# A change to a kernel

A Trainium2 kernel in Tile for eight cores. Each change is traced through the code before it is run; then its result is given, and at the end why.

## The inputs

From the reference program:

~~~python
kernel_name = 'mk_cond_resid_d1_seqx_r4_55f2ae'
~~~

The reference program's inputs, by name, type and shape, before any split over the cores:

~~~text
x: bfloat16 [128, 64, 256]
cond_256: bfloat16 [128, 64]
L0_cond_Wq: bfloat16 [256, 256]
L0_cond_Wk: bfloat16 [256, 256]
L0_cond_Wv: bfloat16 [256, 256]
L0_cond_Wo: bfloat16 [256, 256]
L0_cond_g1w: bfloat16 [256, 64]
L0_cond_g1b: bfloat16 [256]
L0_cond_b1w: bfloat16 [256, 64]
L0_cond_b1b: bfloat16 [256]
L0_cond_g2w: bfloat16 [256, 64]
L0_cond_g2b: bfloat16 [256]
L0_cond_b2w: bfloat16 [256, 64]
L0_cond_b2b: bfloat16 [256]
L0_cond_gate_w: bfloat16 [1024, 256]
L0_cond_hid_w: bfloat16 [1024, 256]
L0_cond_out_w: bfloat16 [256, 1024]
~~~

## The kernel

This version passes the check below. Parts that the changes do not touch are left out, as marked.

~~~python
from contextlib import ExitStack
import concourse.bass as bass
from concourse import mybir
from concourse.libnrt import PhysicalAddress
from concourse.kernels.custom_comms.operand import get_peer_info
from concourse.libnrt import logical_to_physical_core_id
BF = mybir.dt.bfloat16
F32 = mybir.dt.float32
ACT = mybir.ActivationFunctionType
ALU = mybir.AluOpType
AX = mybir.AxisListType
ALL = ("core_a", "core_b", "hbm")
EPS = 1e-6
P = "L0_cond_"
def input_shard_spec():
    return {
        "x": (ALL, None, None),
        "cond_256": (ALL, None),
        P + "gate_w": (ALL, None),
        P + "hid_w": (ALL, None),
        P + "out_w": (None, ALL),
    }
def kernel(tc, ins, outs):
# ... lines 24 to 26 left out
    NH = 2
# ... lines 28 to 32 left out
    ):
        stack.enter_context(tc.manual_schedule())
        x_sb = cp.tile([128, 8, 256], BF, name="x_sb")
        xv = x[:, :, :].rearrange("b l d -> (b l) d").rearrange("(i p) d -> p i d", p=128)
        wsb = {}
        for n in ("Wq", "Wk", "Wv", "Wo"):
            wsb[n] = cp.tile([128, 2, 256], BF, name="sb" + n)
        gw_sb = cp.tile([128, 4, 2, 64], BF, name="gw_sb")
        gwT = cp.tile([65, 4, 256], BF, name="gwT")
        t_sb = cp.tile([16, 64], BF, name="t_sb")
        tT = cp.tile([65, 16], BF, name="tT")
        fsb = cp.tile([128, 768], BF, name="fsb")
        def wview(n):
            return ins[P + n][:, :].rearrange("(o p) d -> p o d", p=128)
        def bias_load(eng, i, n):
            eng.dma_start(out=gwT[64:65, i, :], in_=ins[P + n + "b"][:].rearrange("(o d) -> o d", o=1))
        nc.sync.dma_start(out=x_sb[:, 0:4, :], in_=xv[:, 0:4, :])
# ... lines 50 to 68 left out
        ident = cp.tile([128, 128], BF, name="ident")
# ... lines 70 to 73 left out
        par_e = cp.tile([128, 2, 64], F32, name="par_e")
# ... lines 75 to 84 left out
        sel = cp.tile([128, 8, 64], BF, name="sel")
        oh = cp.tile([128, 16, 64], BF, name="oh")
        def build_oh():
            nc.gpsimd.tensor_copy(out=oh[:], in_=ident[:, 0:16].unsqueeze(2).broadcast_to([128, 16, 64]))
        def build_sel():
            for j in range(4):
                s = slice(32 * j, 32 * j + 32)
                nc.gpsimd.tensor_copy(out=sel[s], in_=ident[s, 32 * j : 32 * j + 8].unsqueeze(2).broadcast_to([32, 8, 64]))
        warm = cp.tile([128, 512], BF, name="warm")
        nc.vector.memset(warm[:], 0.0)
        epsb = cp.tile([128, 1], F32, name="epsb")
        nc.vector.memset(epsb[:], EPS)
        mhalf = cp.tile([128, 4], F32, name="mhalf")
        nc.vector.memset(mhalf[:], -0.5)
        ones_bd = cp.tile([128, 32], BF, name="ones_bd")
# ... lines 100 to 103 left out
        mxs = [cp.tile([128, 4, 32], BF, name="mx%d" % i) for i in range(4)]
        for m in mxs:
            nc.vector.memset(m[:], 0.0)
        vbd = [cp.tile([128, 8, 8, 2, 16], BF, name="vbd%d" % h) for h in range(2)]
        nc.vector.memset(vbd[0][:], 0.0)
        pmask = cp.tile([128, 2], F32, name="pmask")
        nc.vector.reduce_sum(out=pmask[:], in_=par_e[:], axis=AX.X)
        banks = []
        def at(shape, dt, name):
            return ps.tile(shape, dt, name=name, tag="b%d" % banks.pop(0), bufs=1)
        gb = cp.tile([128, 4, 2, 16], BF, name="gb")
        cpss, gpss = {}, {}
        def cond_t(w0, n):
            cps = cpss[w0] = at([64, n, 256], BF, "cps")
            for w in range(w0, w0 + n):
                for oc in range(2):
                    nc.tensor.transpose(cps[:, w - w0, oc * 128 : oc * 128 + 128], gw_sb[:, w, oc, :], ident[:])
        def cond_tev(w0, n):
            nc.vector.tensor_copy(out=gwT[0:64, w0 : w0 + n, :], in_=cpss[w0][:])
        def cond_mm(w0, n):
            gps = gpss[w0] = at([128, n, 2, 16], F32, "gps")
            for w in range(w0, w0 + n):
                for dc in range(2):
                    nc.tensor.matmul(
                        gps[:, w - w0, dc, :], lhsT=gwT[:, w, dc * 128 : dc * 128 + 128], rhs=tT[:], start=True, stop=True
                    )
        def cond_ev(w0, n):
            nc.vector.tensor_copy(out=gb[:, w0 : w0 + n], in_=gpss[w0][:])
        wT = {n: cp.tile([128, 2, 256], BF, name="T" + n) for n in wsb}
        wpss = {}
        def weight_t(n):
            wps = wpss[n] = at([128, 2, 256], BF, "wps")
            for dc in range(2):
                for oc in range(2):
                    nc.tensor.transpose(wps[:, dc, oc * 128 : oc * 128 + 128], wsb[n][:, oc, dc * 128 : dc * 128 + 128], ident[:])
        def weight_ev(n, eng):
            wps = wpss[n]
            if n == "Wv":
                for dc in range(2):
                    nc.vector.tensor_copy(
                        out=wT[n][:, dc, :].rearrange("p (r k d) -> p r k d", r=2, k=8),
                        in_=wps[:, dc, :].rearrange("p (k r d) -> p r k d", r=2, k=8),
                    )
            elif eng == "a":
                nc.scalar.activation(out=wT[n][:], in_=wps[:], func=ACT.Copy)
            else:
                nc.vector.tensor_copy(out=wT[n][:], in_=wps[:])
        bq = cp.tile([128, 2, 16], F32, name="bq")
        bvT = cp.tile([128, 256], BF, name="bvT")
        nc.vector.memset(bvT[:], 0.0)
        bps = {}
        def bias_q_mm():
            p = bps["q"] = at([128, 2, 16], F32, "bqp")
            for c in range(2):
                for dc in range(2):
                    nc.tensor.matmul(
                        p[:, c, :], lhsT=wT["Wq"][:, dc, c * 128 : c * 128 + 128], rhs=gb[:, 1, dc, :], start=dc == 0, stop=dc == 1
                    )
        def bias_q_ev():
            nc.vector.tensor_copy(out=bq[:], in_=bps["q"][:])
        def bias_v_mm():
            p = bps["v"] = at([16, 256], F32, "bvp")
            for dc in range(2):
                nc.tensor.matmul(p[:], lhsT=gb[:, 1, dc, :], rhs=wT["Wv"][:, dc, :], start=dc == 0, stop=dc == 1)
        def bias_v_ev():
            nc.vector.tensor_copy(out=bvT[0:16], in_=bps["v"][:])
        chunks = [(0, 2), (2, 2), (4, 2), (6, 1), (7, 1)]
        ystage = [cp.tile([128, n, 256], BF, name="ystage%d" % i) for i, (_, n) in enumerate(chunks)]
        recvb = [cp.tile([128, 8, n, 256], BF, name="recvb%d" % i) for i, (_, n) in enumerate(chunks)]
        ov = out[:, :, :].rearrange("b l d -> (b l) d").rearrange("(r i p) d -> p r i d", p=128, i=8)
        gful = cp.tile([128, 4, 2, 1024], BF, name="gful")
        def spread(w, hf):
            for dc in range(2):
                nc.gpsimd.tensor_copy(
                    out=gful[:, w, dc, hf * 512 : hf * 512 + 512].rearrange("p (b l) -> p b l", l=64),
                    in_=gb[:, w, dc, hf * 8 : hf * 8 + 8].unsqueeze(2).broadcast_to([128, 8, 64]),
                )
        class Norm:
            def __init__(self, src, w, hf):
# ... lines 183 to 185 left out
                self.ss = cp.tile([128, 4], F32, name="ss" + t)
                self.ms = cp.tile([128, 4], F32, name="ms" + t)
                self.rs = cp.tile([128, 4], F32, name="rs" + t)
                self.xn = cp.tile([128, 4, 256], BF, name="xn" + t)
                self.hT = cp.tile([128, 2, 512], BF, name="hT" + t)
                self.sq = [cp.tile([128, 256], BF, name="sq%s%d" % (t, i)) for i in range(4)]
            def square(self, i, eng):
                if eng == "a":
                    nc.scalar.activation(
                        out=self.sq[i][:], in_=self.src[:, i, :], func=ACT.Square, accum_out=self.ss[:, i : i + 1]
                    )
                else:
                    nc.vector.tensor_tensor_reduce(
                        out=self.sq[i][:], in0=self.src[:, i, :], in1=self.src[:, i, :], scale=1.0, scalar=0.0,
                        op0=ALU.mult, op1=ALU.add, accum_out=self.ss[:, i : i + 1],
                    )
            def ln(self):
                nc.scalar.activation(out=self.ms[:], in_=self.ss[:], func=ACT.Ln, scale=1.0 / 256, bias=epsb[:, 0:1])
            def rsq(self):
                nc.scalar.activation(out=self.rs[:], in_=self.ms[:], func=ACT.Exp, scale=-0.5)
            def mean(self, q):
                s = slice(2 * q, 2 * q + 2)
                nc.vector.tensor_scalar(
                    out=self.ms[:, s], in0=self.ss[:, s], scalar1=1.0 / 256, scalar2=EPS, op0=ALU.mult, op1=ALU.add
                )
            def rpow(self, q, eng):
                s = slice(2 * q, 2 * q + 2)
                if eng == "g":
                    nc.gpsimd.tensor_tensor(out=self.rs[:, s], in0=self.ms[:, s], in1=mhalf[:, s], op=ALU.pow)
                else:
                    nc.scalar.activation(out=self.rs[:, s], in_=self.ms[:, s], func=ACT.Ln)
                    nc.scalar.activation(out=self.rs[:, s], in_=self.rs[:, s], func=ACT.Exp, scale=-0.5)
            def scale(self, q):
                for i in (2 * q, 2 * q + 1):
                    nc.vector.tensor_scalar(
                        out=self.xn[:, i, :], in0=self.src[:, i, :], scalar1=self.rs[:, i : i + 1], scalar2=None, op0=ALU.mult
                    )
            def transpose(self, q):
                if self.w == 0:
                    if q == 0:
                        self.tp = at([128, 2, 512], BF, "tp")
                    tp, off = self.tp, q * 256
                else:
                    tp, off = at([128, 2, 256], BF, "tpq"), 0
                    self.tp[q] = tp
                for i in range(2):
                    for dc in range(2):
                        nc.tensor.transpose(
                            tp[:, dc, off + i * 128 : off + i * 128 + 128],
                            self.xn[:, 2 * q + i, dc * 128 : dc * 128 + 128],
                            ident[:],
                        )
            def gain(self, dc):
                w, hf, tp, hT = self.w, self.hf, self.tp, self.hT
                if hf == 0:
                    nc.vector.tensor_tensor(
                        out=hT[:, dc].rearrange("p (b l) -> p b l", l=64),
                        in0=tp[:, dc].rearrange("p (b l) -> p b l", l=64),
                        in1=gb[:, w, dc, 0:8].unsqueeze(2).broadcast_to([128, 8, 64]),
                        op=ALU.mult,
                    )
                else:
                    nc.vector.tensor_tensor(out=hT[:, dc], in0=tp[:, dc], in1=gful[:, w, dc, 512:1024], op=ALU.mult)
            def shift(self, eng):
                e = nc.vector if eng == "v" else nc.gpsimd
                for dc in range(2):
                    e.tensor_tensor(
                        out=self.hT[:, dc], in0=self.hT[:, dc], in1=gful[:, 1, dc, self.hf * 512 : self.hf * 512 + 512], op=ALU.add
                    )
            def qgain(self, q):
                o = self.hf * 512 + q * 256
                for dc in range(2):
                    nc.vector.tensor_tensor(
                        out=self.hT[:, dc, q * 256 : q * 256 + 256], in0=self.tp[q][:, dc], in1=gful[:, 2, dc, o : o + 256], op=ALU.mult
                    )
            def qshift(self, q, eng):
                o = self.hf * 512 + q * 256
                e = nc.vector if eng == "v" else nc.gpsimd
                for dc in range(2):
                    h = self.hT[:, dc, q * 256 : q * 256 + 256]
                    e.tensor_tensor(out=h, in0=h, in1=gful[:, 3, dc, o : o + 256], op=ALU.add)
        qs, kms, oTs, x1s, x2s, h1s, h2s = {}, {}, {}, {}, {}, {}, {}
        kps, qps, vps = {}, {}, {}
        for hf in range(2):
            qs[hf] = cp.tile([128, 2, 512], BF, name="q_sb%d" % hf)
            kms[hf] = cp.tile([128, 2, 8, 2, 64], BF, name="km%d" % hf)
            oTs[hf] = cp.tile([128, 2, 512], BF, name="oT%d" % hf)
            x1s[hf] = cp.tile([128, 4, 256], BF, name="x1_%d" % hf)
        def k_mm(hf, c):
            hT = h1s[hf]
            kp = kps[hf, c] = at([128, 512], F32, "kp")
            for dc in range(2):
                nc.tensor.matmul(
                    kp[:], lhsT=wT["Wk"][:, dc, c * 128 : c * 128 + 128], rhs=hT[:, dc, :], start=dc == 0, stop=dc == 1
                )
        def q_mm(hf, c):
            qp = qps[hf, c] = at([128, 512], F32, "qp")
            for dc in range(2):
                nc.tensor.matmul(
                    qp[:], lhsT=wT["Wq"][:, dc, c * 128 : c * 128 + 128], rhs=h1s[hf][:, dc, :], start=dc == 0, stop=dc == 1
                )
        def k_ev(hf, c, r, eng="a"):
            out_ = kms[hf][:, c, :, r, :]
            in_ = kps[hf, c][:].rearrange("p (b m) -> p b m", m=64)
            if eng == "a":
                nc.scalar.activation(out=out_, in_=in_, func=ACT.Copy, scale=pmask[:, r : r + 1])
            else:
                nc.vector.tensor_scalar(out=out_, in0=in_, scalar1=pmask[:, r : r + 1], scalar2=None, op0=ALU.mult)
        def q_ev(hf, c, eng="v"):
            if True:
                if eng == "a":
                    nc.scalar.activation(out=qs[hf][:, c, :], in_=qps[hf, c][:], func=ACT.Copy)
                else:
                    nc.vector.tensor_copy(out=qs[hf][:, c, :], in_=qps[hf, c][:])
                return
            nc.vector.tensor_tensor(
                out=qs[hf][:, c, :].rearrange("p (b l) -> p b l", l=64),
                in0=qps[hf, c][:].rearrange("p (b l) -> p b l", l=64),
                in1=bq[:, c, hf * 8 : hf * 8 + 8].unsqueeze(2).broadcast_to([128, 8, 64]),
                op=ALU.add,
            )
        def v_mm(hf, g):
            hT = h1s[hf]
            vp = vps[hf, g] = at([128, 4, 128], F32, "vp")
            for b4 in range(4):
                b = g * 4 + b4
                last = 1
                for dc in range(last + 1):
                    for r in range(2):
                        nc.tensor.matmul(
                            vp[64 * r : 64 * r + 64, b4, :],
                            lhsT=hT[:, dc, b * 64 : b * 64 + 64] if dc < 2 else oh[:, hf * 8 + b, :],
                            rhs=wT["Wv"][:, dc, r * 128 : r * 128 + 128] if dc < 2 else bvT[:, r * 128 : r * 128 + 128],
                            start=dc == 0,
                            stop=dc == last,
                        )
        def v_ev(hf, g, r, eng):
            s = slice(64 * r, 64 * r + 64)
            out_ = vbd[hf][s, g * 4 : g * 4 + 4, :, r, :].rearrange("p b k d -> p (b k) d")
            in_ = vps[hf, g][s].rearrange("p b (k d) -> p (b k) d", d=16)
            if eng == "a":
                nc.scalar.activation(out=out_, in_=in_, func=ACT.Copy)
            else:
                nc.vector.tensor_copy(out=out_, in_=in_)
        units = [(hf, c) for hf in range(2) for c in range(2)]
        U = [dict() for _ in units]
        def sS(u):
            hf, c = units[u]
            q_sb, km = qs[hf], kms[hf]
            S = [at([128, 512], F32, "Sx%d" % j) for j in range(4)]
            for b in range(8):
                b2, bp = b // 2, b % 2
                for j in range(4):
                    r32 = slice(32 * j, 32 * j + 32)
                    nc.tensor.matmul(
                        S[j][64 * bp : 64 * bp + 64, b2 * 128 : b2 * 128 + 128],
                        lhsT=q_sb[r32, c, b * 64 : b * 64 + 64],
                        rhs=km[r32, c, b].rearrange("p r m -> p (r m)"),
                        start=True,
                        stop=True,
                        tile_position=(32 * j, 64 * bp),
                    )
            U[u]["S"] = S
        def sR(u, j):
            nc.vector.tensor_reduce(
                out=mxs[u][:, j, 0:8],
                in_=U[u]["S"][j][:].rearrange("p (a m) -> p a m", m=64),
                axis=AX.X,
                op=ALU.max,
                negate=True,
            )
        def sT(u):
            mps = U[u]["mps"] = at([128, 128], BF, "mps")
            nc.tensor.transpose(mps[:], mxs[u][:].rearrange("p a b -> p (a b)"), ident[:])
        def sM(u):
            mT = U[u]["mT"] = cp.tile([128, 128], BF, name="mT%d" % u)
            nc.vector.tensor_copy(out=mT[:], in_=U[u]["mps"][:])
        def sST(u):
# ... lines 364 to 366 left out
            ST = [at([128, 512], F32, "ST%d" % j) for j in range(4)]
# ... lines 368 to 390 left out
                    )
            U[u]["ST"] = ST
        def sE(u, j):
            PT = U[u]["PT", j] = wp.tile([128, 512], BF, name="PT", bufs=16)
            nc.scalar.activation(out=PT[:], in_=U[u]["ST"][j][:], func=ACT.Exp, scale=0.25)
        def sPV(u):
            hf, c = units[u]
            den = U[u]["den"] = at([128, 512], F32, "den")
            pv = U[u]["pv"] = at([128, 512], F32, "pv")
            for j in range(4):
                nc.tensor.matmul(
                    den[32 * j : 32 * j + 32, :],
                    lhsT=ones_bd[:],
                    rhs=U[u]["PT", j][:],
                    start=True,
                    stop=True,
                    tile_position=(0, 32 * j),
                )
            for b in range(8):
                for j in range(4):
                    nc.tensor.matmul(
                        pv[32 * j : 32 * j + 32, b * 64 : b * 64 + 64],
                        lhsT=vbd[hf][:, b, c * 4 + j].rearrange("p r d -> p (r d)"),
                        rhs=U[u]["PT", j][:, b * 64 : b * 64 + 64],
                        start=True,
                        stop=True,
                        tile_position=(0, 32 * j),
                    )
        def sLn(u):
            lden = U[u]["lden"] = wp.tile([128, 512], F32, name="lden", bufs=4)
            nc.scalar.activation(out=lden[:], in_=U[u]["den"][:], func=ACT.Ln)
        def sLe(u):
            rden = U[u]["rden"] = wp.tile([128, 512], F32, name="rden", bufs=4)
            nc.scalar.activation(out=rden[:], in_=U[u]["lden"][:], func=ACT.Exp, scale=-1.0)
        def sO(u):
            hf, c = units[u]
            nc.vector.tensor_tensor(out=oTs[hf][:, c, :], in0=U[u]["pv"][:], in1=U[u]["rden"][:], op=ALU.mult)
        aps = {}
        def o_mm(hf, i2):
            oT = oTs[hf]
            ap = aps[hf, i2] = at([128, 2, 256], F32, "ap")
            for i in range(2):
                t0 = (i2 * 2 + i) * 128
                for c in range(2):
                    nc.tensor.matmul(
                        ap[:, i, :], lhsT=oT[:, c, t0 : t0 + 128], rhs=wT["Wo"][:, c, :], start=c == 0, stop=c == 1
                    )
        def o_ev(hf, i2):
            xs = x_sb[:, hf * 4 : hf * 4 + 4, :]
            nc.vector.tensor_tensor(
                out=x1s[hf][:, i2 * 2 : i2 * 2 + 2, :], in0=aps[hf, i2][:], in1=xs[:, i2 * 2 : i2 * 2 + 2, :], op=ALU.add
            )
        for hf in range(2):
            x2s[hf] = cp.tile([128, 4, 256], F32, name="x2_%d" % hf)
        def resid(hf, q):
            s = slice(2 * q, 2 * q + 2)
            nc.gpsimd.tensor_tensor(
                out=x2s[hf][:, s], in0=x1s[hf][:, s], in1=x_sb[:, hf * 4 + 2 * q : hf * 4 + 2 * q + 2, :], op=ALU.add
            )
        aTs = {}
        ghs, sgs, yps = {}, {}, {}
        FF = [(0, 4), (4, 2), (6, 2)]
        for i, k_ in enumerate(FF):
            aTs[k_] = cp.tile([128, 8, k_[1] * 128], BF, name="aT%d" % i)
        def f_mm(key, hc):
            t0, n = key
            hf = t0 // 4
            ts = slice((t0 % 4) * 128, (t0 % 4 + n) * 128)
            g, h = at([128, 512], F32, "fg"), at([128, 512], F32, "fh")
            for k, o in ((0, g), (1, h)):
                for dc in range(2):
                    f0 = k * 256 + dc * 128
                    nc.tensor.matmul(
                        o[:, 0 : n * 128], lhsT=fw[:, hc, f0 : f0 + 128], rhs=h2s[hf][:, dc, ts], start=dc == 0, stop=dc == 1
                    )
            ghs[key, hc] = (g, h)
        def f_si(key, hc):
            n = key[1]
            g, h = ghs[key, hc]
            sg = sgs[key, hc] = wp.tile([128, n * 128], BF, name="sg%d" % n, bufs=4)
            nc.scalar.activation(out=sg[:], in_=g[:, 0 : n * 128], func=ACT.Silu)
        def f_mu(key, hc):
            n = key[1]
            g, h = ghs[key, hc]
            sg = sgs[key, hc]
            nc.vector.tensor_tensor(out=aTs[key][:, hc, :], in0=h[:, 0 : n * 128], in1=sg[:], op=ALU.mult)
        def outp(tile_i, p):
            key = [k_ for k_ in FF if k_[0] <= tile_i < k_[0] + k_[1]][0]
            i = tile_i - key[0]
            if p == 0:
                yps[tile_i] = at([128, 256], F32, "yp")
            for hc in (2 * p, 2 * p + 1):
                nc.tensor.matmul(
                    yps[tile_i][:],
                    lhsT=aTs[key][:, hc, i * 128 : i * 128 + 128],
                    rhs=fw[:, hc, 512:768],
                    start=hc == 0,
                    stop=hc == 7,
                )
        def out_ev(tile_i):
            k = [j for j, (c0, cn) in enumerate(chunks) if c0 <= tile_i < c0 + cn][0]
            yp = yps[tile_i]
            nc.vector.tensor_tensor(
                out=ystage[k][:, tile_i - chunks[k][0], :], in0=yp[:], in1=x2s[tile_i // 4][:, tile_i % 4, :], op=ALU.add
            )
# ... lines 496 to 524 left out
        n1 = [Norm(x_sb[:, 4 * h : 4 * h + 4, :], 0, h) for h in range(2)]
        n2 = [Norm(x1s[h][:], 2, h) for h in range(2)]
        for h in range(2):
            h1s[h], h2s[h] = n1[h].hT, n2[h].hT
        fw = cp.tile([128, 8, 768], BF, name="fw")
        mine = cp.tile([128, 768], BF, name="mine")
        fT = {}
        def warm_up():
            nc.tensor.matmul(wm[:], lhsT=warm[:, 0:128], rhs=warm[:], start=True, stop=True)
        def t_mm():
            tps[0] = at([64, 16], BF, "tps")
            nc.tensor.transpose(tps[0][:], t_sb[:], ident[0:16, 0:16])
        def t_ev():
            nc.vector.tensor_copy(out=tT[0:64, :], in_=tps[0][:])
        def fT_mm():
            fT[0] = at([128, 768], BF, "fT")
            for k in range(6):
                nc.tensor.transpose(fT[0][:, 128 * k : 128 * k + 128], fsb[:, 128 * k : 128 * k + 128], ident[:])
        def fT_ev():
            nc.vector.tensor_copy(out=mine[:], in_=fT[0][:])
        def zero_v(h):
            nc.gpsimd.memset(vbd[h][:].rearrange("p b c r d -> p (b c r d)").bitcast(F32), 0.0)
        warm_up()
        warm_up()
        zero_v(1)
        warm_up()
        warm_up()
        build_sel()
        warm_up()
        warm_up()
        n1[0].square(2, "v")
        n1[0].square(0, "a")
        n1[0].square(3, "v")
        banks[:] = [1]
        cond_t(0, 1)
        n1[0].square(1, "a")
        banks[:] = [2]
        t_mm()
        banks[:] = [3]
        weight_t("Wk")
        n1[0].ln()
        cond_tev(0, 1)
        t_ev()
        n1[0].rsq()
        banks[:] = [4]
        cond_mm(0, 1)
        n1[0].scale(0)
        weight_ev("Wk", "a")
        banks[:] = [5]
        cond_t(1, 1)
        banks[:] = [6]
        weight_t("Wq")
        cond_ev(0, 1)
        cond_tev(1, 1)
        spread(0, 1)
        n1[0].scale(1)
        banks[:] = [7]
        n1[0].transpose(0)
        weight_ev("Wq", "a")
        banks[:] = [1]
        cond_mm(1, 1)
        banks[:] = [2]
        weight_t("Wv")
        cond_ev(1, 1)
        n1[0].transpose(1)
        weight_ev("Wv", "v")
        warm_up()
        spread(1, 0)
        warm_up()
        n1[1].square(2, "a")
        n1[0].gain(0)
        warm_up()
        warm_up()
        n1[1].square(1, "a")
        n1[0].gain(1)
        banks[:] = [4]
        fT_mm()
        n1[1].square(3, "a")
        spread(1, 1)
        banks[:] = [3]
        weight_t("Wo")
        n1[1].square(0, "a")
        n1[0].shift("v")
        n1[1].ln()
        n1[1].rsq()
        fT_ev()
        banks[:] = [5]
        cond_t(2, 2)
        weight_ev("Wo", "a")
        banks[:] = [1]
        k_mm(0, 1)
        n1[1].scale(0)
        with tc.collective(replica_groups=[list(range(8))], shared_outs=[fw[:]], sems=1) as cc:
            (recv,) = cc.sems
            inc = cc.remote_dma_broadcast_einops(fw[:], mine[:], remote_sem=recv, repeat="R p f -> S p R f")
# ... lines 620 to 622 left out
                replica_groups=[list(range(8))], shared_outs=[r[:] for r in recvb], sems=len(chunks), alternate_barrier_sems=True
            )
        )
        banks[:] = [6]
        q_mm(0, 1)
        n1[1].scale(1)
        k_ev(0, 1, 0, "a")
        cond_tev(2, 2)
        banks[:] = [2]
        n1[1].transpose(0)
        q_ev(0, 1, "v")
        k_ev(0, 1, 1, "a")
        n1[1].transpose(1)
        banks[:] = [0]
        cond_mm(2, 2)
        banks[:] = [7]
        k_mm(0, 0)
        cond_ev(2, 2)
        n1[1].gain(0)
        spread(3, 1)
        banks[:] = [4, 3, 5, 1]
        sS(1)
        n1[1].gain(1)
        k_ev(0, 0, 0, "a")
        banks[:] = [6]
        q_mm(0, 0)
        sR(1, 2)
        k_ev(0, 0, 1, "a")
        banks[:] = [0]
        v_mm(0, 0)
        n1[1].shift("g")
        sR(1, 3)
        q_ev(0, 0, "a")
        banks[:] = [2]
        v_mm(0, 1)
        sR(1, 1)
        v_ev(0, 0, 0, "a")
        banks[:] = [5, 7, 1, 6]
        sS(0)
        sR(1, 0)
        v_ev(0, 1, 0, "a")
        v_ev(0, 1, 1, "a")
        sR(0, 1)
        banks[:] = [3]
        sT(1)
        spread(2, 1)
        v_ev(0, 0, 1, "a")
        banks[:] = [4]
        k_mm(1, 1)
        sM(1)
        sR(0, 2)
        banks[:] = [2, 7, 3, 0]
        sST(1)
        k_ev(1, 1, 0, "a")
        sR(0, 3)
        spread(2, 0)
        banks[:] = [1]
        q_mm(1, 1)
        sR(0, 0)
        sE(1, 2)
        banks[:] = [6]
        k_mm(1, 0)
        sE(1, 0)
        spread(3, 0)
        q_ev(1, 1, "v")
        sE(1, 1)
        banks[:] = [3]
        sT(0)
        banks[:] = [5]
        q_mm(1, 0)
        sM(0)
        k_ev(1, 0, 0, "v")
        sE(1, 3)
        banks[:] = [2, 1, 3, 7]
        sST(0)
        k_ev(1, 1, 1, "a")
        k_ev(1, 0, 1, "v")
        banks[:] = [0]
        v_mm(1, 1)
        sE(0, 0)
        banks[:] = [4, 6]
        sPV(1)
        sE(0, 1)
        v_ev(1, 1, 0, "v")
        sE(0, 3)
        banks[:] = [2]
        v_mm(1, 0)
        v_ev(1, 1, 1, "v")
        sLn(1)
        v_ev(1, 0, 0, "v")
        sLe(1)
        banks[:] = [1, 7, 0, 4]
        sS(3)
        sE(0, 2)
        sR(3, 0)
        v_ev(1, 0, 1, "a")
        sO(1)
        banks[:] = [3, 1]
        sPV(0)
        q_ev(1, 0, "a")
        sR(3, 3)
        sLn(0)
        sR(3, 1)
        banks[:] = [2, 6, 5, 4]
        sS(2)
        sLe(0)
        sR(3, 2)
        sO(0)
        banks[:] = [3]
        sT(3)
        sM(3)
        sR(2, 2)
        banks[:] = [7]
        o_mm(0, 0)
        banks[:] = [0]
        o_mm(0, 1)
        sR(2, 3)
        o_ev(0, 0)
        banks[:] = [1, 3, 5, 4]
        sST(3)
        sR(2, 0)
        n2[0].square(1, "a")
        resid(0, 0)
        n2[0].square(0, "a")
        sR(2, 1)
        sE(3, 1)
        n2[0].mean(0)
        o_ev(0, 1)
        banks[:] = [7]
        sT(2)
        n2[0].rpow(0, "g")
        sE(3, 2)
        sM(2)
        n2[0].square(2, "v")
        n2[0].square(3, "a")
        resid(0, 1)
        banks[:] = [2, 6, 3, 0]
        sST(2)
        n2[0].scale(0)
        sE(3, 0)
        n2[0].mean(1)
        sE(3, 3)
        banks[:] = [5]
        n2[0].transpose(0)
        n2[0].rpow(1, "g")
        sE(2, 3)
        banks[:] = [7, 1]
        sPV(3)
        sE(2, 2)
        n2[0].scale(1)
        sE(2, 1)
        n2[0].qgain(0)
        banks[:] = [4]
        n2[0].transpose(1)
        sE(2, 0)
        n2[0].qshift(0, "g")
        sLn(3)
        n2[0].qgain(1)
        banks[:] = [0, 3]
        sPV(2)
        n2[0].qshift(1, "v")
        sLe(3)
        sLn(2)
        banks[:] = [5, 6]
        f_mm(FF[0], 1)
        sO(3)
        sLe(2)
        banks[:] = [2, 7]
        f_mm(FF[0], 5)
        sO(2)
        banks[:] = [4, 0]
        f_mm(FF[0], 2)
        f_si(FF[0], 1)
        banks[:] = [1, 3]
        f_mm(FF[0], 4)
        f_si(FF[0], 5)
        f_mu(FF[0], 1)
        f_si(FF[0], 2)
        banks[:] = [5]
        o_mm(1, 1)
        f_mu(FF[0], 5)
        f_si(FF[0], 4)
        banks[:] = [2, 6]
        f_mm(FF[0], 0)
        o_ev(1, 1)
        f_mu(FF[0], 4)
        n2[1].square(2, "a")
        resid(1, 1)
        banks[:] = [4, 7]
        f_mm(FF[0], 6)
        n2[1].square(3, "a")
        f_mu(FF[0], 2)
        f_si(FF[0], 0)
        n2[1].mean(1)
        banks[:] = [1]
        o_mm(1, 0)
        n2[1].rpow(1, "g")
        f_si(FF[0], 6)
        f_mu(FF[0], 0)
        banks[:] = [5, 3]
        f_mm(FF[0], 3)
        n2[1].scale(1)
        f_mu(FF[0], 6)
        banks[:] = [0]
        n2[1].transpose(1)
        f_si(FF[0], 3)
        banks[:] = [2]
        outp(1, 0)
        n2[1].qgain(1)
        banks[:] = [4]
        outp(3, 0)
        banks[:] = [6]
        outp(2, 0)
        f_mu(FF[0], 3)
        n2[1].qshift(1, "g")
        banks[:] = [7]
        outp(0, 0)
        banks[:] = [5, 0]
        f_mm(FF[0], 7)
        o_ev(1, 0)
        n2[1].square(1, "v")
        resid(1, 0)
        outp(0, 1)
        n2[1].square(0, "v")
        f_si(FF[0], 7)
        outp(1, 1)
        n2[1].mean(0)
        banks[:] = [3, 1]
        f_mm(FF[2], 7)
        f_mu(FF[0], 7)
        n2[1].rpow(0, "g")
        outp(2, 1)
        f_si(FF[2], 7)
        outp(3, 1)
        outp(3, 2)
        f_mu(FF[2], 7)
        outp(3, 3)
        n2[1].scale(0)
        outp(1, 2)
        outp(1, 3)
        out_ev(3)
        banks[:] = [5]
        n2[1].transpose(0)
        out_ev(1)
        banks[:] = [0, 3]
        f_mm(FF[2], 5)
        n2[1].qgain(0)
        outp(0, 2)
        n2[1].qshift(0, "v")
        f_si(FF[2], 5)
        outp(0, 3)
        outp(2, 2)
        out_ev(0)
        gather(0, True)
        banks[:] = [1, 4]
        f_mm(FF[1], 3)
        f_mu(FF[2], 5)
        banks[:] = [2, 5]
        f_mm(FF[1], 7)
        f_si(FF[1], 3)
        banks[:] = [0, 7]
        f_mm(FF[1], 5)
        f_mu(FF[1], 3)
        f_si(FF[1], 7)
        banks[:] = [3, 1]
        f_mm(FF[1], 4)
        f_mu(FF[1], 7)
        f_si(FF[1], 5)
        banks[:] = [4, 2]
        f_mm(FF[1], 1)
        f_mu(FF[1], 5)
        f_si(FF[1], 4)
        banks[:] = [5, 0]
        f_mm(FF[2], 0)
        f_mu(FF[1], 4)
        f_si(FF[1], 1)
        banks[:] = [7, 3]
        f_mm(FF[1], 2)
        f_mu(FF[1], 1)
        f_si(FF[2], 0)
        banks[:] = [1, 4]
        f_mm(FF[1], 0)
        f_mu(FF[2], 0)
        f_si(FF[1], 2)
        banks[:] = [2, 5]
        f_mm(FF[1], 6)
        f_mu(FF[1], 2)
        f_si(FF[1], 0)
        outp(2, 3)
        f_mu(FF[1], 0)
        f_si(FF[1], 6)
        banks[:] = [0, 7]
        f_mm(FF[2], 3)
        out_ev(2)
        gather(1)
        banks[:] = [3]
        outp(5, 0)
        f_mu(FF[1], 6)
        f_si(FF[2], 3)
        outp(5, 1)
        outp(5, 2)
        f_mu(FF[2], 3)
        outp(5, 3)
        banks[:] = [1]
        outp(4, 0)
        out_ev(5)
        outp(4, 1)
        outp(4, 2)
        outp(4, 3)
        banks[:] = [4, 2]
        f_mm(FF[2], 2)
        out_ev(4)
        gather(2)
        banks[:] = [6, 5]
        f_mm(FF[2], 1)
        f_si(FF[2], 2)
        banks[:] = [0, 7]
        f_mm(FF[2], 4)
        f_mu(FF[2], 2)
        f_si(FF[2], 1)
        banks[:] = [3, 1]
        f_mm(FF[2], 6)
        f_mu(FF[2], 1)
        f_si(FF[2], 4)
        banks[:] = [4]
        outp(7, 0)
        f_mu(FF[2], 4)
        f_si(FF[2], 6)
        banks[:] = [2]
        outp(6, 0)
        outp(6, 1)
        f_mu(FF[2], 6)
        outp(6, 2)
        outp(6, 3)
        outp(7, 1)
        out_ev(6)
        gather(3)
        outp(7, 2)
        outp(7, 3)
        out_ev(7)
        gather(4)
~~~

## The check

Each version is built for the chip and then run in the instruction-level simulator with its race detector on. The run must end, and the outputs must be finite and agree with the reference within bounds. A version can fail by a data race, a semaphore race, a deadlock, NaN or inf, wrong values, a read of memory that it has not written, or a refusal by the build. The simulator fills memory that was never written with NaN and refuses most reads of bytes that still belong to an earlier tile. Tile gives a tile its slot at its first write; tiles of one tag take their slots in the order in which the code first writes them, while other ready work may be reordered; a deadlock over slots is found when the kernel is built. The race detector takes semaphore waits and drains, with what follows from them, as order. Queue order serves between TensorE's matmuls and transposes, except in the row-tile case below; on another engine it does not order a compute instruction's write after an earlier compute instruction's read, whatever the distance. It also counts as data races, when nothing orders them, two engines on one PSUM bank and 32-partition quadrant, reads included; two matmuls from different row tiles of one tiling mode into one bank and quadrant; and two Pool instructions in which different Q7 cores both read or both write the same 16 partitions, the cores being counted from each operand's start partition. A wait on an engine's compute instruction covers its earlier compute instructions. Most reads of SBUF or PSUM bytes last written under another tensor's name are refused, padding included.

## Change 1, to the kernel above

~~~diff
--- before.py
+++ after.py
@@ -215,9 +215,10 @@
                 else:
                     nc.scalar.activation(out=self.rs[:, s], in_=self.ms[:, s], func=ACT.Ln)
                     nc.scalar.activation(out=self.rs[:, s], in_=self.rs[:, s], func=ACT.Exp, scale=-0.5)
-            def scale(self, q):
+            def scale(self, q, eng):
+                e = nc.vector if eng == "v" else nc.gpsimd
                 for i in (2 * q, 2 * q + 1):
-                    nc.vector.tensor_scalar(
+                    e.tensor_scalar(
                         out=self.xn[:, i, :], in0=self.src[:, i, :], scalar1=self.rs[:, i : i + 1], scalar2=None, op0=ALU.mult
                     )
             def transpose(self, q):
@@ -284,6 +285,22 @@
                 nc.tensor.matmul(
                     qp[:], lhsT=wT["Wq"][:, dc, c * 128 : c * 128 + 128], rhs=h1s[hf][:, dc, :], start=dc == 0, stop=dc == 1
                 )
+        kfs = {}
+        def k_full(hf, c, eng):
+            kf = kfs[hf, c] = cp.tile([128, 512], BF, name="kf%d%d" % (hf, c))
+            if eng == "a":
+                nc.scalar.activation(out=kf[:], in_=kps[hf, c][:], func=ACT.Copy)
+            else:
+                nc.vector.tensor_copy(out=kf[:], in_=kps[hf, c][:])
+        def k_mask(hf, c, r, eng):
+            e = nc.vector if eng == "v" else nc.gpsimd
+            e.tensor_scalar(
+                out=kms[hf][:, c, :, r, :],
+                in0=kfs[hf, c][:].rearrange("p (b m) -> p b m", m=64),
+                scalar1=pmask[:, r : r + 1],
+                scalar2=None,
+                op0=ALU.mult,
+            )
         def k_ev(hf, c, r, eng="a"):
             out_ = kms[hf][:, c, :, r, :]
             in_ = kps[hf, c][:].rearrange("p (b m) -> p b m", m=64)
@@ -546,74 +563,79 @@
             nc.gpsimd.memset(vbd[h][:].rearrange("p b c r d -> p (b c r d)").bitcast(F32), 0.0)
         warm_up()
         warm_up()
-        zero_v(1)
-        warm_up()
-        warm_up()
         build_sel()
         warm_up()
         warm_up()
-        n1[0].square(2, "v")
-        n1[0].square(0, "a")
+        warm_up()
+        warm_up()
+        n1[0].square(0, "v")
+        n1[0].square(1, "a")
         n1[0].square(3, "v")
         banks[:] = [1]
         cond_t(0, 1)
-        n1[0].square(1, "a")
+        n1[0].square(2, "a")
         banks[:] = [2]
-        t_mm()
-        banks[:] = [3]
         weight_t("Wk")
+        zero_v(1)
         n1[0].ln()
         cond_tev(0, 1)
+        banks[:] = [3]
+        t_mm()
+        n1[0].rsq()
+        warm_up()
+        weight_ev("Wk", "v")
+        n1[0].scale(0, "g")
         t_ev()
-        n1[0].rsq()
         banks[:] = [4]
+        cond_t(1, 1)
+        n1[0].scale(1, "v")
+        banks[:] = [5]
         cond_mm(0, 1)
-        n1[0].scale(0)
-        weight_ev("Wk", "a")
-        banks[:] = [5]
-        cond_t(1, 1)
         banks[:] = [6]
         weight_t("Wq")
+        cond_tev(1, 1)
+        warm_up()
         cond_ev(0, 1)
-        cond_tev(1, 1)
+        weight_ev("Wq", "a")
+        banks[:] = [7]
+        weight_t("Wv")
         spread(0, 1)
-        n1[0].scale(1)
-        banks[:] = [7]
+        banks[:] = [1]
         n1[0].transpose(0)
-        weight_ev("Wq", "a")
-        banks[:] = [1]
+        weight_ev("Wv", "v")
+        banks[:] = [2]
         cond_mm(1, 1)
-        banks[:] = [2]
-        weight_t("Wv")
-        cond_ev(1, 1)
-        n1[0].transpose(1)
-        weight_ev("Wv", "v")
-        warm_up()
-        spread(1, 0)
         warm_up()
         n1[1].square(2, "a")
+        warm_up()
+        n1[1].square(1, "v")
+        n1[0].transpose(1)
+        cond_ev(1, 1)
+        n1[1].square(3, "a")
+        spread(1, 0)
         n1[0].gain(0)
-        warm_up()
-        warm_up()
-        n1[1].square(1, "a")
+        banks[:] = [3]
+        fT_mm()
+        n1[1].square(0, "a")
+        banks[:] = [4]
+        weight_t("Wo")
+        n1[1].ln()
         n1[0].gain(1)
-        banks[:] = [4]
-        fT_mm()
-        n1[1].square(3, "a")
-        spread(1, 1)
-        banks[:] = [3]
-        weight_t("Wo")
-        n1[1].square(0, "a")
-        n1[0].shift("v")
-        n1[1].ln()
         n1[1].rsq()
-        fT_ev()
+        weight_ev("Wo", "a")
+        n1[1].scale(0, "g")
+        n1[1].scale(1, "v")
         banks[:] = [5]
         cond_t(2, 2)
-        weight_ev("Wo", "a")
-        banks[:] = [1]
-        k_mm(0, 1)
-        n1[1].scale(0)
+        n1[0].shift("v")
+        spread(1, 1)
+        banks[:] = [6]
+        n1[1].transpose(0)
+        n1[1].transpose(1)
+        fT_ev()
+        banks[:] = [7]
+        q_mm(0, 1)
+        n1[1].gain(0)
         with tc.collective(replica_groups=[list(range(8))], shared_outs=[fw[:]], sems=1) as cc:
             (recv,) = cc.sems
             inc = cc.remote_dma_broadcast_einops(fw[:], mine[:], remote_sem=recv, repeat="R p f -> S p R f")
@@ -623,335 +645,334 @@
                 replica_groups=[list(range(8))], shared_outs=[r[:] for r in recvb], sems=len(chunks), alternate_barrier_sems=True
             )
         )
-        banks[:] = [6]
-        q_mm(0, 1)
-        n1[1].scale(1)
-        k_ev(0, 1, 0, "a")
+        banks[:] = [0]
+        k_mm(0, 1)
         cond_tev(2, 2)
+        q_ev(0, 1, "a")
+        n1[1].gain(1)
         banks[:] = [2]
-        n1[1].transpose(0)
-        q_ev(0, 1, "v")
-        k_ev(0, 1, 1, "a")
-        n1[1].transpose(1)
+        k_mm(0, 0)
+        k_full(0, 1, "v")
+        n1[1].shift("g")
+        banks[:] = [1]
+        v_mm(0, 0)
+        k_full(0, 0, "a")
+        k_mask(0, 1, 0, "v")
+        banks[:] = [4]
+        v_mm(0, 1)
+        k_mask(0, 1, 1, "v")
+        v_ev(0, 0, 0, "a")
+        k_mask(0, 0, 1, "v")
+        banks[:] = [3, 5, 6, 7]
+        sS(1)
+        v_ev(0, 1, 0, "a")
+        v_ev(0, 0, 1, "v")
         banks[:] = [0]
-        cond_mm(2, 2)
+        q_mm(0, 0)
+        v_ev(0, 1, 1, "a")
+        k_mask(0, 0, 0, "g")
+        sR(1, 2)
+        banks[:] = [2]
+        q_mm(1, 0)
+        q_ev(0, 0, "a")
+        sR(1, 1)
+        banks[:] = [1]
+        k_mm(1, 1)
+        q_ev(1, 0, "a")
+        sR(1, 3)
+        banks[:] = [4]
+        v_mm(1, 0)
+        k_full(1, 1, "a")
+        sR(1, 0)
+        banks[:] = [6, 0, 5, 2]
+        sS(0)
+        k_mask(1, 1, 1, "g")
+        v_ev(1, 0, 0, "a")
         banks[:] = [7]
-        k_mm(0, 0)
-        cond_ev(2, 2)
-        n1[1].gain(0)
-        spread(3, 1)
-        banks[:] = [4, 3, 5, 1]
-        sS(1)
-        n1[1].gain(1)
-        k_ev(0, 0, 0, "a")
-        banks[:] = [6]
-        q_mm(0, 0)
-        sR(1, 2)
-        k_ev(0, 0, 1, "a")
+        q_mm(1, 1)
+        sR(0, 1)
+        v_ev(1, 0, 1, "a")
+        banks[:] = [1]
+        sT(1)
+        banks[:] = [3]
+        k_mm(1, 0)
+        sR(0, 0)
+        q_ev(1, 1, "a")
         banks[:] = [0]
-        v_mm(0, 0)
-        n1[1].shift("g")
-        sR(1, 3)
-        q_ev(0, 0, "a")
-        banks[:] = [2]
-        v_mm(0, 1)
-        sR(1, 1)
-        v_ev(0, 0, 0, "a")
-        banks[:] = [5, 7, 1, 6]
-        sS(0)
-        sR(1, 0)
-        v_ev(0, 1, 0, "a")
-        v_ev(0, 1, 1, "a")
-        sR(0, 1)
-        banks[:] = [3]
-        sT(1)
-        spread(2, 1)
-        v_ev(0, 0, 1, "a")
-        banks[:] = [4]
-        k_mm(1, 1)
+        v_mm(1, 1)
         sM(1)
         sR(0, 2)
-        banks[:] = [2, 7, 3, 0]
+        banks[:] = [4, 7, 6, 1]
         sST(1)
-        k_ev(1, 1, 0, "a")
+        v_ev(1, 1, 0, "a")
         sR(0, 3)
+        banks[:] = [5]
+        cond_mm(2, 2)
+        v_ev(1, 1, 1, "v")
+        sE(1, 3)
+        banks[:] = [2]
+        sT(0)
+        sE(1, 1)
+        cond_ev(2, 2)
+        sM(0)
+        k_full(1, 0, "v")
         spread(2, 0)
-        banks[:] = [1]
-        q_mm(1, 1)
-        sR(0, 0)
         sE(1, 2)
+        banks[:] = [1, 0, 5, 2]
+        sST(0)
+        sE(1, 0)
+        k_mask(1, 1, 0, "v")
+        k_mask(1, 0, 1, "v")
+        sE(0, 1)
+        spread(3, 1)
+        banks[:] = [7, 6, 3, 4]
+        sS(3)
+        k_mask(1, 0, 0, "v")
+        sE(0, 0)
+        sR(3, 2)
+        sE(0, 2)
+        banks[:] = [0, 1]
+        sPV(1)
+        spread(2, 1)
+        sR(3, 0)
+        sE(0, 3)
+        sR(3, 3)
+        sLn(1)
+        banks[:] = [3, 5]
+        sPV(0)
+        spread(3, 0)
+        sR(3, 1)
+        sLe(1)
+        banks[:] = [2, 7, 0, 4]
+        sS(2)
+        sLn(0)
+        sO(1)
         banks[:] = [6]
-        k_mm(1, 0)
-        sE(1, 0)
-        spread(3, 0)
-        q_ev(1, 1, "v")
-        sE(1, 1)
-        banks[:] = [3]
-        sT(0)
-        banks[:] = [5]
-        q_mm(1, 0)
-        sM(0)
-        k_ev(1, 0, 0, "v")
-        sE(1, 3)
-        banks[:] = [2, 1, 3, 7]
-        sST(0)
-        k_ev(1, 1, 1, "a")
-        k_ev(1, 0, 1, "v")
-        banks[:] = [0]
-        v_mm(1, 1)
-        sE(0, 0)
-        banks[:] = [4, 6]
-        sPV(1)
-        sE(0, 1)
-        v_ev(1, 1, 0, "v")
-        sE(0, 3)
-        banks[:] = [2]
-        v_mm(1, 0)
-        v_ev(1, 1, 1, "v")
-        sLn(1)
-        v_ev(1, 0, 0, "v")
-        sLe(1)
-        banks[:] = [1, 7, 0, 4]
-        sS(3)
-        sE(0, 2)
-        sR(3, 0)
-        v_ev(1, 0, 1, "a")
-        sO(1)
-        banks[:] = [3, 1]
-        sPV(0)
-        q_ev(1, 0, "a")
-        sR(3, 3)
-        sLn(0)
-        sR(3, 1)
-        banks[:] = [2, 6, 5, 4]
-        sS(2)
+        sT(3)
         sLe(0)
-        sR(3, 2)
+        sR(2, 2)
+        sM(3)
         sO(0)
-        banks[:] = [3]
-        sT(3)
-        sM(3)
-        sR(2, 2)
-        banks[:] = [7]
-        o_mm(0, 0)
-        banks[:] = [0]
-        o_mm(0, 1)
-        sR(2, 3)
-        o_ev(0, 0)
-        banks[:] = [1, 3, 5, 4]
+        banks[:] = [3, 1, 0, 6]
         sST(3)
         sR(2, 0)
-        n2[0].square(1, "a")
-        resid(0, 0)
-        n2[0].square(0, "a")
+        banks[:] = [5]
+        o_mm(0, 1)
         sR(2, 1)
+        sE(3, 0)
+        sR(2, 3)
         sE(3, 1)
-        n2[0].mean(0)
+        banks[:] = [2]
+        o_mm(0, 0)
+        sE(3, 3)
         o_ev(0, 1)
+        sE(3, 2)
         banks[:] = [7]
         sT(2)
+        n2[0].square(2, "v")
+        resid(0, 1)
+        n2[0].square(3, "a")
+        o_ev(0, 0)
+        banks[:] = [3, 1]
+        sPV(3)
+        n2[0].mean(1)
+        sM(2)
+        n2[0].square(0, "a")
+        n2[0].square(1, "v")
+        n2[0].rpow(1, "g")
+        banks[:] = [4, 6, 5, 0]
+        sST(2)
+        sLn(3)
+        n2[0].mean(0)
         n2[0].rpow(0, "g")
-        sE(3, 2)
-        sM(2)
-        n2[0].square(2, "v")
-        n2[0].square(3, "a")
-        resid(0, 1)
-        banks[:] = [2, 6, 3, 0]
-        sST(2)
-        n2[0].scale(0)
-        sE(3, 0)
-        n2[0].mean(1)
-        sE(3, 3)
-        banks[:] = [5]
+        n2[0].scale(1, "v")
+        sE(2, 2)
+        sE(2, 0)
+        resid(0, 0)
+        banks[:] = [2]
+        n2[0].transpose(1)
+        n2[0].scale(0, "v")
+        sE(2, 3)
+        n2[0].qgain(1)
+        banks[:] = [7]
         n2[0].transpose(0)
-        n2[0].rpow(1, "g")
-        sE(2, 3)
-        banks[:] = [7, 1]
-        sPV(3)
-        sE(2, 2)
-        n2[0].scale(1)
         sE(2, 1)
-        n2[0].qgain(0)
-        banks[:] = [4]
-        n2[0].transpose(1)
-        sE(2, 0)
-        n2[0].qshift(0, "g")
-        sLn(3)
-        n2[0].qgain(1)
-        banks[:] = [0, 3]
-        sPV(2)
         n2[0].qshift(1, "v")
         sLe(3)
+        n2[0].qgain(0)
+        banks[:] = [3, 5]
+        sPV(2)
+        n2[0].qshift(0, "v")
+        sO(3)
         sLn(2)
-        banks[:] = [5, 6]
+        banks[:] = [4, 0]
+        f_mm(FF[0], 5)
+        sLe(2)
+        banks[:] = [2, 6]
+        f_mm(FF[0], 3)
+        sO(2)
+        banks[:] = [7, 3]
+        f_mm(FF[0], 6)
+        f_si(FF[0], 5)
+        f_si(FF[0], 3)
+        banks[:] = [1, 5]
+        f_mm(FF[0], 7)
+        f_mu(FF[0], 5)
+        f_si(FF[0], 6)
+        f_mu(FF[0], 3)
+        banks[:] = [4, 2]
         f_mm(FF[0], 1)
-        sO(3)
-        sLe(2)
-        banks[:] = [2, 7]
-        f_mm(FF[0], 5)
-        sO(2)
-        banks[:] = [4, 0]
+        f_mu(FF[0], 6)
+        f_si(FF[0], 7)
+        f_mu(FF[0], 7)
+        banks[:] = [0]
+        o_mm(1, 0)
+        f_si(FF[0], 1)
+        banks[:] = [7, 6]
+        f_mm(FF[0], 0)
+        o_ev(1, 0)
+        f_mu(FF[0], 1)
+        n2[1].square(1, "a")
+        resid(1, 0)
+        banks[:] = [1, 3]
         f_mm(FF[0], 2)
-        f_si(FF[0], 1)
-        banks[:] = [1, 3]
-        f_mm(FF[0], 4)
-        f_si(FF[0], 5)
-        f_mu(FF[0], 1)
-        f_si(FF[0], 2)
+        f_si(FF[0], 0)
+        n2[1].square(0, "v")
+        n2[1].mean(0)
+        f_mu(FF[0], 0)
+        n2[1].rpow(0, "g")
         banks[:] = [5]
         o_mm(1, 1)
-        f_mu(FF[0], 5)
-        f_si(FF[0], 4)
-        banks[:] = [2, 6]
-        f_mm(FF[0], 0)
+        f_si(FF[0], 2)
+        banks[:] = [4, 0]
+        f_mm(FF[0], 4)
+        n2[1].scale(0, "g")
         o_ev(1, 1)
-        f_mu(FF[0], 4)
+        f_mu(FF[0], 2)
         n2[1].square(2, "a")
         resid(1, 1)
-        banks[:] = [4, 7]
-        f_mm(FF[0], 6)
-        n2[1].square(3, "a")
-        f_mu(FF[0], 2)
-        f_si(FF[0], 0)
+        banks[:] = [2]
+        outp(2, 0)
+        banks[:] = [7]
+        n2[1].transpose(0)
+        f_si(FF[0], 4)
+        n2[1].square(3, "v")
+        outp(2, 1)
         n2[1].mean(1)
+        banks[:] = [6]
+        outp(1, 0)
+        n2[1].qgain(0)
+        n2[1].rpow(1, "g")
+        outp(1, 1)
+        f_mu(FF[0], 4)
         banks[:] = [1]
-        o_mm(1, 0)
-        n2[1].rpow(1, "g")
-        f_si(FF[0], 6)
-        f_mu(FF[0], 0)
-        banks[:] = [5, 3]
-        f_mm(FF[0], 3)
-        n2[1].scale(1)
-        f_mu(FF[0], 6)
-        banks[:] = [0]
-        n2[1].transpose(1)
-        f_si(FF[0], 3)
-        banks[:] = [2]
-        outp(1, 0)
-        n2[1].qgain(1)
-        banks[:] = [4]
+        outp(0, 0)
+        outp(0, 1)
+        n2[1].qshift(0, "g")
+        banks[:] = [5]
         outp(3, 0)
-        banks[:] = [6]
-        outp(2, 0)
-        f_mu(FF[0], 3)
-        n2[1].qshift(1, "g")
-        banks[:] = [7]
-        outp(0, 0)
-        banks[:] = [5, 0]
-        f_mm(FF[0], 7)
-        o_ev(1, 0)
-        n2[1].square(1, "v")
-        resid(1, 0)
-        outp(0, 1)
-        n2[1].square(0, "v")
-        f_si(FF[0], 7)
-        outp(1, 1)
-        n2[1].mean(0)
-        banks[:] = [3, 1]
-        f_mm(FF[2], 7)
-        f_mu(FF[0], 7)
-        n2[1].rpow(0, "g")
-        outp(2, 1)
-        f_si(FF[2], 7)
-        outp(3, 1)
-        outp(3, 2)
-        f_mu(FF[2], 7)
-        outp(3, 3)
-        n2[1].scale(0)
+        outp(0, 2)
         outp(1, 2)
         outp(1, 3)
-        out_ev(3)
-        banks[:] = [5]
-        n2[1].transpose(0)
+        n2[1].scale(1, "g")
+        outp(3, 1)
         out_ev(1)
-        banks[:] = [0, 3]
-        f_mm(FF[2], 5)
-        n2[1].qgain(0)
-        outp(0, 2)
-        n2[1].qshift(0, "v")
-        f_si(FF[2], 5)
+        banks[:] = [3, 4]
+        f_mm(FF[1], 6)
+        banks[:] = [7, 0]
+        f_mm(FF[1], 4)
+        f_si(FF[1], 6)
         outp(0, 3)
-        outp(2, 2)
+        f_mu(FF[1], 6)
+        f_si(FF[1], 4)
+        banks[:] = [6, 3]
+        f_mm(FF[1], 3)
         out_ev(0)
         gather(0, True)
-        banks[:] = [1, 4]
-        f_mm(FF[1], 3)
-        f_mu(FF[2], 5)
-        banks[:] = [2, 5]
-        f_mm(FF[1], 7)
+        banks[:] = [4, 7]
+        f_mm(FF[1], 5)
+        f_mu(FF[1], 4)
         f_si(FF[1], 3)
-        banks[:] = [0, 7]
-        f_mm(FF[1], 5)
+        outp(3, 2)
         f_mu(FF[1], 3)
-        f_si(FF[1], 7)
-        banks[:] = [3, 1]
-        f_mm(FF[1], 4)
-        f_mu(FF[1], 7)
         f_si(FF[1], 5)
-        banks[:] = [4, 2]
-        f_mm(FF[1], 1)
+        outp(3, 3)
+        banks[:] = [1]
+        n2[1].transpose(1)
         f_mu(FF[1], 5)
-        f_si(FF[1], 4)
-        banks[:] = [5, 0]
-        f_mm(FF[2], 0)
-        f_mu(FF[1], 4)
-        f_si(FF[1], 1)
-        banks[:] = [7, 3]
-        f_mm(FF[1], 2)
-        f_mu(FF[1], 1)
-        f_si(FF[2], 0)
-        banks[:] = [1, 4]
+        banks[:] = [0, 6]
         f_mm(FF[1], 0)
-        f_mu(FF[2], 0)
-        f_si(FF[1], 2)
-        banks[:] = [2, 5]
-        f_mm(FF[1], 6)
-        f_mu(FF[1], 2)
+        out_ev(3)
+        n2[1].qgain(1)
+        outp(2, 2)
         f_si(FF[1], 0)
         outp(2, 3)
+        n2[1].qshift(1, "g")
+        banks[:] = [3, 4]
+        f_mm(FF[1], 2)
         f_mu(FF[1], 0)
-        f_si(FF[1], 6)
-        banks[:] = [0, 7]
-        f_mm(FF[2], 3)
         out_ev(2)
         gather(1)
-        banks[:] = [3]
+        banks[:] = [7, 5]
+        f_mm(FF[1], 1)
+        f_si(FF[1], 2)
+        banks[:] = [1, 0]
+        f_mm(FF[1], 7)
+        f_mu(FF[1], 2)
+        f_si(FF[1], 1)
+        banks[:] = [6, 2]
+        f_mm(FF[2], 3)
+        f_mu(FF[1], 1)
+        f_si(FF[1], 7)
+        banks[:] = [3, 4]
+        f_mm(FF[2], 5)
+        f_mu(FF[1], 7)
+        f_si(FF[2], 3)
+        banks[:] = [7]
         outp(5, 0)
-        f_mu(FF[1], 6)
-        f_si(FF[2], 3)
+        f_mu(FF[2], 3)
+        f_si(FF[2], 5)
         outp(5, 1)
         outp(5, 2)
-        f_mu(FF[2], 3)
+        f_mu(FF[2], 5)
         outp(5, 3)
-        banks[:] = [1]
+        banks[:] = [5, 1]
+        f_mm(FF[2], 0)
+        out_ev(5)
+        banks[:] = [0, 6]
+        f_mm(FF[2], 6)
+        f_si(FF[2], 0)
+        banks[:] = [2]
         outp(4, 0)
-        out_ev(5)
+        f_mu(FF[2], 0)
+        f_si(FF[2], 6)
         outp(4, 1)
         outp(4, 2)
+        f_mu(FF[2], 6)
         outp(4, 3)
-        banks[:] = [4, 2]
-        f_mm(FF[2], 2)
+        banks[:] = [3, 4]
+        f_mm(FF[2], 1)
         out_ev(4)
         gather(2)
-        banks[:] = [6, 5]
-        f_mm(FF[2], 1)
-        f_si(FF[2], 2)
-        banks[:] = [0, 7]
+        banks[:] = [7, 5]
         f_mm(FF[2], 4)
-        f_mu(FF[2], 2)
         f_si(FF[2], 1)
-        banks[:] = [3, 1]
-        f_mm(FF[2], 6)
+        banks[:] = [1, 0]
+        f_mm(FF[2], 2)
         f_mu(FF[2], 1)
         f_si(FF[2], 4)
+        banks[:] = [6, 2]
+        f_mm(FF[2], 7)
+        f_mu(FF[2], 4)
+        f_si(FF[2], 2)
+        banks[:] = [3]
+        outp(6, 0)
+        f_mu(FF[2], 2)
+        f_si(FF[2], 7)
         banks[:] = [4]
         outp(7, 0)
-        f_mu(FF[2], 4)
-        f_si(FF[2], 6)
-        banks[:] = [2]
-        outp(6, 0)
         outp(6, 1)
-        f_mu(FF[2], 6)
+        f_mu(FF[2], 7)
         outp(6, 2)
         outp(6, 3)
         outp(7, 1)
~~~

### Trace

1. Hunks in order.
 a. `scale(self, q, eng)` gains an engine. It touches `xn`, `src`, `rs`, all in SBUF.
 b. New `k_full` copies `kps` from PSUM to new bf16 tiles `kf00`..`kf11`. New `k_mask` multiplies `kf` by `pmask` into `kms`, on vector or gpsimd. `k_ev` is no longer called.
 c. Opening schedule: `zero_v(1)` moves after `weight_t("Wk")`; squares, conditioning, weight transposes and Norm steps are reordered with new banks.
 d. The rest up to the last `outp` calls: new order and banks for attention, MLP and gathers; all K evacuation goes through `kf`.

2. Operands of the new instructions. `k_mask(...,"g")` has `in0=kfs[hf, c][:]`, `pmask`, and `out=kms`: all SBUF, so the Trainium skill's ban on PSUM for GpSimd is not met. `scale(q,"g")` reads `x_sb` or `x1s`, with `rs` as a `[P,1]` scalar: SBUF again. `k_full` reads PSUM through ScalarE or VectorE only. Shapes: `kf` viewed as [128,8,64] matches `kms[hf][:, c, :, r, :]`, [128,8,64]. Every call to `scale` passes an engine. Legal.

3. Are all `kf`/`kms` bytes written before being read? `k_full` runs for (0,1), (0,0), (1,1), (1,0), each after its `k_mm` and before its masks. Masks: (0,1) r=0,1 before `sS(1)`; (0,0) r=1,0 before `sS(0)`; (1,1) r=1 and 0 before `sS(3)`; (1,0) r=1,0 before `sS(2)`. `qs` is written by `q_ev` (0,1), (0,0), (1,0), (1,1) before those same `sS` calls. Values: the mask now follows a bf16 rounding instead of preceding it; the Norm and Q paths already use that precision. Closed.

4. Opening banks. Bank 1: `cond_t(0,1)`, freed by `cond_tev(0,1)`, then `n1[0].transpose(0)`. Bank 2: `Wk`, freed by `weight_ev("Wk","v")`, then `cond_mm(1,1)`. Bank 3: `t_mm`, freed by `t_ev`, then `fT_mm`. Bank 4: `cond_t(1,1)`, then `Wo` after `cond_tev(1,1)`. Bank 5: `cond_mm(0,1)`, then `cond_t(2,2)` after `cond_ev(0,1)`. Bank 6: `Wq`, then `n1[1].transpose`. Bank 7: `Wv`, then `q_mm(0,1)`. Each freeing reader is written before the next taker, so no bank cycle. `cond_mm(0,1)` comes after both `cond_tev(0,1)` and `t_ev`. `ln()` follows squares 0,1,3,2; on the second half it follows 2,1,3,0. `gain` for hf 1 needs `spread(0,1)`, which is earlier; `shift("v")` needs `spread(1,0)`, earlier. `fT_ev` precedes the broadcast of `mine`.

5. Does moving `zero_v(1)` expose NaN? `vbd[1]` is first written otherwise by `v_ev(1,0,0,"a")`, far later in order, and Tile orders this overlap. `build_sel` uses 32-partition operands starting at 32j, yet each j reads and writes its own rows of `ident` and `sel`. The newly added Pool operations all start at partition 0 over 128 partitions, so core numbering agrees among them. Likely closed.

6. Attention banks. `k_mm(0,1)` 0; `k_mm(0,0)` 2; `v_mm(0,0)` 1 after both `n1[0]` gains; `v_mm(0,1)` 4 after `weight_ev("Wo")`. `sS(1)` takes 3,5,6,7: freed by `fT_ev`, `cond_tev(2,2)`, both `n1[1]` gains, `q_ev(0,1)`. `sS(0)` takes 6,0,5,2: `sR(1,2)`, `q_ev(0,0)`, `sR(1,1)`, `q_ev(1,0)`. `sST(1)` 4,7,6,1: `v_ev(1,0,1)`, `q_ev(1,1)`, `sR(0,0)`, `sM(1)`. `sST(0)` 1,0,5,2: `sE(1,3)`, `v_ev(1,1,1)`, `cond_ev(2,2)`, `sM(0)`. `sS(3)` 7,6,3,4: `sE(1,1)`, `sE(1,2)`, `k_full(1,0)`, `sE(1,0)`. `sPV(1)` 0,1 after `sE(0,1)` and `sE(0,0)`; `sPV(0)` 3,5 after `sR(3,2)` and `sE(0,2)`. `sS(2)` 2,7,0,4: `sE(0,3)`, `sR(3,0)`, `sLn(1)`, `sR(3,3)`. `sST(3)` 3,1,0,6: `sLn(0)`, `sO(1)`, `sR(2,2)`, `sM(3)`. `sST(2)` 4,6,5,0: `sR(2,3)`, `sE(3,3)`, `o_ev(0,1)`, `sE(3,2)`. All freed earlier. Eight `v_ev` calls are present; each `sT` follows its four `sR`. Part of `sST` is left out; its visible allocation is unchanged.

7. PSUM collisions: `v_ev(0,0,0,"a")` and `v_ev(0,0,1,"v")` share bank 1 but use partitions 0–63 and 64–127, different quadrants. Row tiles in `sS` keep one j per bank. Closed.

8. MLP. Multiplies for FF[0] run 5,3,6,7,1,0,2,4. `outp(2,0)` needs 0,1; `outp(2,1)` needs 2,3; `outp(0,2)` needs 4,5 and follows `f_mu(FF[0],4)`. Tight bank: `f_mm(FF[1],5)` on 4,7 needs g of FF[1],4, freed by `f_si(FF[1],4)`, earlier. `f_mm(FF[1],7)` takes 1 after `qgain(1)` and 0 after `f_si(FF[1],0)`. FF[2] starts after `qshift(1,"g")`; `outp(6,1)` follows `f_mu(FF[2],2)`. At most four `sg` tiles are live. Each visible gather follows its `out_ev` calls; `gather`'s body and the weight-arrival wait are left out.

9. Space: is there room for 4 × 1024 bytes? Bytes per partition: constants through `pmask` 27132; `gb`, `wT`, `bq`, `bvT` to 32124; `ystage` and `recvb` to 68988; `gful` to 85372; four Norms (6192 each) to 110140; `qs`, `kms`, `oT`, `x1`, `x2` to 138812; `aT`, `fw`, `mine`, `mT` to 170044; `PT` 16384, `lden`/`rden` 16384, `sg` 6144 to 208956. With `kf`: 213052. The Trainium skill gives about 208 KiB, 212992.

10. That is 60 bytes over if every tile counts. But `oh` (2048) is written only by `build_oh`, and `bq` (128) only by `bias_q_ev`; neither is called in the printed schedule. A tile gets its slot at its first write, so these drop out: 210876, leaving 2116 bytes before small padding. Tiles in left-out lines could consume that, so this stays open but shows no proven overflow.

11. Weighing: order, banks, initial writes and engine legality all close. The riskiest new access is the Pool `k_mask(1,1,1,"g")` feeding `sS(3)`, closed by `k_full(1,1,"a")` before it and Tile's dependency on `kms`. The residual threat is a build refusal for space from `kf`; the printed tiles that are written fit. The forecast is a pass, with that reservation.

Verdict before the run: it passes the check (chance of passing: 69 in 100).

### Result

The version was refused by the build.

~~~text
ValueError: Not enough space for pool "work" with 38 kb per partition, max_allocated=0 in MemoryType.SB. There was 37.53125 kb per partition left
Pool allocated at kernel.py:36
~~~

## Trying a fix

Step 9 found this fault; step 10 wrongly dismissed it. Its `PT`, `lden`/`rden` and `sg` total is the message's 38 kb for "work". Only 37.53125 kb is left, 480 bytes short, after the four `kf` tiles' 4096. Dropping one `lden` buffer surely frees 2048.

~~~diff
--- before.py
+++ after.py
@@ -435,5 +435,5 @@
                     )
         def sLn(u):
-            lden = U[u]["lden"] = wp.tile([128, 512], F32, name="lden", bufs=4)
+            lden = U[u]["lden"] = wp.tile([128, 512], F32, name="lden", bufs=3)
             nc.scalar.activation(out=lden[:], in_=U[u]["den"][:], func=ACT.Ln)
         def sLe(u):
~~~

The pool "work" falls to 36 kb against 37.53125 kb left, so it fits. The new risk is slot reuse: `lden` is first written for units 1, 0, 3, 2, and unit 2 takes the slot of unit 1. Its only reader, `sLe(1)`, stands long before `sLn(2)`, so there is no slot cycle, and Tile orders the reuse. The refusal came before the schedule was checked, so a hidden fault in the new order remains the main risk. Chance of passing: 85 in 100.

The patched version passed the check.

The run confirms that freeing 2048 bytes lets "work" fit and that the new order passes with it; the patched version was not run on a chip. The patch cures the fault and keeps the whole change. It gives up one spare `lden` slot, so `sLn(2)` must wait for `sLe(1)`. `rden`, also with `bufs=4` for four units, could be cut instead. Whether `oh` and `bq` were reserved stays untested.

## Why change 1 failed

The rule comes from the message: a pool must find room for all its slots in what the other pools leave, or the build refuses. No other printed hunk adds a tile. Without the new ones "work" would have fitted with 3616 bytes to spare; that margin protected the same `bufs=16` and `bufs=4` in the passing kernel.

On a chip. The build refuses this version, so no program exists and nothing reaches a chip.

The trace in hindsight. Step 10 dropped `oh` and `bq` because "A tile gets its slot at its first write", assuming that a tile never written costs its pool nothing; slot timing alone does not say what a pool reserves.

It also set padding aside as small. Rounding each tile to 32 bytes per partition adds 260 bytes: 28 for `epsb`, 16 for `mhalf`, 24 for `pmask` and 192 for the twelve `ss`, `ms` and `rs` tiles. The printed sum is then 213312, 320 over 212992, with `oh` and `bq` kept.

If the limit is 212992, the message implies 174560 bytes outside "work". The padded printed sum is 174400, close to that, so `oh` and `bq` were likely reserved; dropping them leaves 2336 bytes, instead of 160, for the left-out lines to explain. The passing run does not decide this, since the patched version shrinks "work" by more than the shortage.

Step 11's "the printed tiles that are written fit" holds as arithmetic but settles nothing, since it rests on step 10's exclusion. Step 11 did name a refusal for space as the residual threat, yet it forecast a pass on the strength of that exclusion.

To carry over. When a change adds tiles to a nearly full SBUF, sum every declared tile with `bufs` and 32-byte rounding, and do not subtract a tile merely because its writer is never called.
